# A change to a kernel

A Trainium2 kernel in raw Bass. Each change is traced through the code before it is run; then its result is given, and at the end why.

## The inputs

From the reference program:

~~~python
kernel_name = 'mk_adj_resnorm_d2_adj_r2_90cfc2'
~~~

The reference program's inputs, by name, type and shape:

~~~text
x: float32 [4096, 128]
adj: float32 [4096, 4096]
L0_gnn_x2: float32 [4096, 128]
L0_gnn_eps1: float32 [1]
L0_gnn_eps2: float32 [1]
L0_gnn_W1: float32 [3, 128, 128]
L0_gnn_b1: float32 [3, 128]
L0_gnn_W2: float32 [3, 128, 128]
L0_gnn_b2: float32 [3, 128]
L0_gnn_Wm: float32 [128, 256]
L0_gnn_bm: float32 [128]
L1_gnn_gcn_w: float32 [128, 128]
L1_gnn_gcn_b: float32 [128]
L1_gnn_ln_g: float32 [128]
L1_gnn_ln_b: float32 [128]
L1_gnn_w_in: float32 [128, 512]
L1_gnn_conv_w: float32 [256, 4]
L1_gnn_conv_b: float32 [256]
L1_gnn_w_xp: float32 [256, 40]
L1_gnn_w_dt: float32 [8, 256]
L1_gnn_b_dt: float32 [256]
L1_gnn_A_log: float32 [256, 16]
L1_gnn_D_skip: float32 [256]
L1_gnn_w_out: float32 [256, 128]
~~~

## The kernel

This version passes the check below. Parts that the changes do not touch are left out, as marked.

~~~python
from contextlib import ExitStack
import concourse.bass as bass
from concourse import mybir
F32 = mybir.dt.float32
F32R = mybir.dt.float32r
ALU = mybir.AluOpType
ACT = mybir.ActivationFunctionType
P = 128
N = 4096
D = 128
TILE = 512
TILES = N // TILE
KB = N // P
CH = 4
CHUNKS = KB // CH
CHC = CH * TILE
Q = 4
GROUPS = TILE // 32
RG = TILE // P
# ... lines 20 to 26 left out
def wait(eng, sem, value):
    if not isinstance(value, int) or value > 0:
        eng.wait_ge(sem, value)
# ... lines 30 to 36 stand in the diff
POOL = (1, 3, 5, 7, 9, 11, 13, 15)
POOL_AFTER = 3
SUM_AFTER = 3
LATE = (S - 2, S - 1)
def gnn_mamba(nc, x, adj, x2, eps1, eps2, W1, b1, W2, b2, Wm, bm, gcn_w, gcn_b, ln_g, ln_b, w_in, conv_w,
# ... lines 42 to 44 left out
    with ctx:
        def sem(name):
            return ctx.enter_context(nc.semaphore(name))
        def sb(name, shape, dt=F32, stack=ctx):
            return stack.enter_context(nc.sbuf_tensor(name, shape, dt))
        adjT = nc.dram_tensor("adjT", ((TILES - 1) * CHUNKS * P, CHC), F32, kind="Internal").ap()
        b_dram = nc.dram_tensor("b_dram", (2 * S, TILE), F32, kind="Internal").ap()
        mid = nc.dram_tensor("mid", (N, D), F32, kind="Internal").ap()
        ident = sb("ident", [P, P])
# ... lines 54 to 63 stand in the diff
        w_in_sb = sb("w_in_sb", [P, 2 * DI])
        conv_w_sb = sb("conv_w_sb", [P, H, TAPS])
        conv_b_sb = sb("conv_b_sb", [P, H])
# ... lines 67 to 72 left out
        w_out_sb = sb("w_out_sb", [P, H, D])
        eps_sb = sb("eps_sb", [P, 2])
        bias_sb = sb("bias_sb", [P, 2, LAYERS])
        stats = sb("stats", [P, RG, 6])
# ... lines 77 to 81 left out
        nb = sb("nb", [P, RG])
# ... lines 83 to 88 left out
        res = [sb(f"res{i}", [P, RG, D]) for i in range(2)]
        state = sb("state", [P, S, H])
        xm = sb("xm", [P, KB, D])
        A = ExitStack()
        xh = [sb(f"xh{k}", [P, KB, D], F32R, A) for k in range(2)]
        xl = [sb(f"xl{k}", [P, KB, D], F32R, A) for k in range(2)]
        ah = [sb(f"ah{k}", [P, CHC], F32R, A) for k in range(2)]
        al = [sb(f"al{k}", [P, CHC], F32R, A) for k in range(2)]
        NROWS = 4
        rows = [sb(f"rows{k}", [P, GROUPS, P], F32, A) for k in range(NROWS)]
        at = [sb(f"at{k}", [P, CH, TILE], F32, A) for k in range(2)]
        w_nat = sb("w_nat", [P, 2 * LAYERS + 2, D], F32, A)
        w_T = sb("w_T", [P, 2 * LAYERS + 2, D], F32, A)
        A1 = ExitStack()
        xs = [xm, sb("xs1", [P, KB, D], F32, A1)]
        A1.close()
        hid = [[sb(f"hid{k}_{l}", [P, TILE], F32, A) for l in range(LAYERS + 1)] for k in range(2)]
        ysum = sb("ysum", [P, RG, D], F32, A)
        xn = sb("xn", [P, RG, D], F32, A)
        A.close()
        B = ExitStack()
        NADJ = 4
        adjc = [sb(f"adjc{k}", [P, CH, TILE], F32, B) for k in range(NADJ)]
        sel = sb("sel", [P, 2 * S], F32R, B)
# ... lines 113 to 119 stand in the diff
        sz = [sb(f"sz{k}", [P, RG, DI], F32, B) for k in range(2)]
        sp_a = sb("sp_a", [P, H, TILE], F32, B)
        sp_r = sb("sp_r", [P, H, TILE], F32, B)
        dt_ = [sb(f"dt{k}", [P, H, TILE], F32, B) for k in range(2)]
        dtu = [sb(f"dtu{k}", [P, H, TILE], F32, B) for k in range(2)]
        bc = [sb(f"bc{k}", [P, TILE], F32R, B) for k in range(2)]
        NDA, NPR, NHS = 4, 4, 4
        LAG = 4
        dA = [sb(f"dA{k}", [P, H, 1 + TILE], F32, B) for k in range(NDA)]
        dBuV = [sb(f"dBuV{k}", [P, H, 1 + TILE], F32, B) for k in range(2)]
        dBuP = [sb(f"dBuP{k}", [P, H, 1 + TILE], F32, B) for k in range(2)]
        hs = [sb(f"hs{k}", [P, H, 1 + TILE], F32, B) for k in range(NHS)]
        pr = [sb(f"pr{k}", [P, H, TILE], F32, B) for k in range(NPR)]
        skip = sb("skip", [P, H, TILE], F32, B)
        yg = sb("yg", [P, RG, DI], F32, B)
        y = sb("y", [P, H, TILE], F32, B)
        b_sb = [sb(f"b_sb{k}", [P, 2, TILE], F32, B) for k in range(2)]
        b_rows = sb("b_rows", [S, TILE], F32, B)
        o_n = sb("o_n", [P, RG, D], F32, B)
        B.close()
        yT = ctx.enter_context(nc.psum_tensor("yT", [P, 2 * TILE], F32))
        turned0 = at + adjc + at
        bank = [yT[:, 0:TILE], yT[:, TILE:]]
        bank += [ctx.enter_context(nc.psum_tensor(f"bank{i}", [P, TILE], F32)) for i in range(2, 8)]
# ... lines 144 to 146 left out
        accB, M0, M1 = bank[7], bank[2], bank[3]
        O = bank[4][:, :].rearrange("p (g d) -> p g d", g=RG)
        M0g = M0[:, :].rearrange("p (g d) -> p g d", g=RG)
        weights_in = sem("weights_in")
        consts_set = sem("consts_set")
        XP = 4
        x_in = [sem(f"x_in{k}") for k in range(2 * XP)]
        x_high, x_low = sem("x_high"), sem("x_low")
        weights_turned, weights_T_ready = sem("weights_turned"), sem("weights_T_ready")
# ... lines 156 to 162 stand in the diff
        layer_product, layer_out = sem("layer_product"), sem("layer_out")
        stacks_merged = sem("stacks_merged")
# ... lines 165 to 171 stand in the diff
        engines_through = sem("engines_through")
        x1_in = sem("x1_in")
        x1_tile_in = [sem(f"x1_tile_in{k}") for k in range(2)]
# ... lines 175 to 181 stand in the diff
        conv_summed, z_product = sem("conv_summed"), sem("z_product")
        u_ready, gate_ready = sem("u_ready"), sem("gate_ready")
        bcdt_product, bcdt_high, bcdt_low = sem("bcdt_product"), sem("bcdt_high"), sem("bcdt_low")
# ... lines 185 to 208 left out
        ring = [it for n in range(S + 2) for it in (("B", n), ("C", n - 2))
                if (it[0] == "B" and n < S and n not in POOL_B) or (it[0] == "C" and n >= 2 and n - 2 not in C_IN_O)]
# ... lines 211 to 214 left out
            return (n - nB(n) + NVB * par) % 2
        def pool_slot(n, par):
# ... lines 217 to 222 stand in the diff
        block = ctx.enter_context(nc.Block())
        def load_rows(eng, quads, it, c):
            for q in quads:
                src = adj[bass.ds(it * TILE, TILE), TILE * c + P * q:TILE * c + P * q + P].rearrange("(g i) c -> i g c", g=GROUPS)
                eng.dma_start(rows[c % NROWS][32 * q:32 * q + 32, :, :], src).then_inc(rows_in[c % NROWS], 16)
        @block.sync
        def _(sp):
# ... lines 230 to 240 left out
            def stage_a(it, store):
                for c in range(CHUNKS):
                    sp.wait_ge(chunk_turned, CHUNKS * it + c + 1)
                    if store:
                        sp.dma_start(adjT[bass.ds(((it - 1) * CHUNKS + c) * P, P), :],
                                     at[c % 2][:, :, :].rearrange("p m t -> p (m t)")).then_inc(chunk_stored[c % 2], 16)
# ... lines 247 to 254 left out
            for k in range(2):
                sp.wait_ge(chunk_stored[k], 16 * ((TILES - 1) * CHUNKS // 2 + 1))
            sp.sem_inc(engines_through, 1)
            for c in range(NROWS, CHUNKS):
                sp.wait_ge(chunk_turned, CHUNKS * TILES + c - NROWS + 1)
                load_rows(sp, range(Q), 0, c)
            def load_adj(a, chunks):
                for c in chunks:
                    if isinstance(a, int) and a == 1 and c < NADJ:
                        sp.wait_ge(chunk_multiplied, CHUNKS * TILES + c + 3)
                    wait(sp, adjT_multiplied, CHUNKS * (a - 1) + c - NADJ + 1)
                    sp.dma_start(adjc[c % NADJ][:, :, :].rearrange("p m t -> p (m t)"),
                                 adjT[bass.ds(((a - 1) * CHUNKS + c) * P, P), :]).then_inc(adjT_in[c % NADJ], 16)
            def load_res(b, par):
                wait(sp, projected, b - 1)
                sp.dma_start(res[par][:, :, :], mid[bass.ds(b * TILE, TILE), :].rearrange("(g p) d -> p g d", g=RG))\
                    .then_inc(x1_tile_in[par], 16)
# ... lines 272 to 292 left out
        def _(pool):
            nc.gpsimd.memset(w_xp_sb[:, :, :], 0.0).then_inc(consts_set, 1)
            nc.gpsimd.memset(w_dt_sb[:, :], 0.0).then_inc(consts_set, 1)
            pool.wait_ge(consts_set, 2)
            loads = []
            def load(dst, src):
                loads.append(dst)
                pool.dma_start(dst, src).then_inc(weights_in, 16)
            for k in range(2):
                pool.wait_ge(x_in[k], 16)
            load(w_nat[:, 0:LAYERS, :], W1.rearrange("l o d -> o l d"))
            load(w_nat[:, LAYERS:2 * LAYERS, :], W2.rearrange("l o d -> o l d"))
            load(w_nat[:, 2 * LAYERS:, :].rearrange("p k d -> p (k d)"), Wm)
            for k, b in enumerate((b1, b2)):
                for l in range(LAYERS):
                    load(bias_sb[:, k, l:l + 1], b[l].rearrange("(p o) -> p o", o=1))
# ... lines 309 to 315 stand in the diff
            load(w_in_sb[:, :], w_in)
            load(conv_w_sb[:, :, :], conv_w.rearrange("(h p) k -> p h k", h=H))
            for at_ in (2 * S, 6 * S):
                load(w_dt_sb[at_:at_ + R, :], w_dt)
            load(A_sb[:, :, :], A_log.rearrange("(h p) s -> p h s", h=H))
            load(w_out_sb[:, :, :], w_out.rearrange("(h p) d -> p h d", h=H))
            for h in range(H):
                for dst, src in ((conv_b_sb, conv_b), (b_dt_sb, b_dt), (D_sb, D_skip)):
                    load(dst[:, h:h + 1], src.rearrange("(h p o) -> h p o", h=H, o=1)[h])
            v = w_xp.rearrange("(h p) j -> p h j", h=H)
            for half in range(2):
                load(w_xp_sb[:, :, 4 * S * half:4 * S * half + 2 * S], v[:, :, R:])
                load(w_xp_sb[:, :, 4 * S * half + 2 * S:4 * S * half + 2 * S + R], v[:, :, 0:R])
            assert len(loads) == WLOADS, len(loads)
            nc.gpsimd.memset(ident[:, :], 0.0).then_inc(consts_set, 1)
            pool.wait_ge(consts_set, 3)
            nc.gpsimd.affine_select(out=ident[:, :], in_=ident[:, :], compare_op=ALU.not_equal, fill=1.0, base=0,
                                    pattern=[[-1, P]], channel_multiplier=1).then_inc(consts_set, 1)
            nc.gpsimd.memset(neg_half[:, :], -0.5).then_inc(consts_set, 1)
# ... lines 335 to 342 stand in the diff
            def norm(it):
                pool.wait_ge(a_var_eps, it + 1)
                nc.gpsimd.tensor_tensor(rs[:, :], ve[:, :], neg_half[:, :], ALU.pow).then_inc(a_inv_dev, 1)
                pool.wait_ge(a_inv_dev, it + 1)
                nc.gpsimd.tensor_tensor(nb[:, :], mr[:, :], rs[:, :], ALU.mult).then_inc(a_mean_scaled, 1)
                pool.wait_ge(x1_normed, RG * (it + 1))
                pool.dma_start(mid[bass.ds(it * TILE, TILE), :].rearrange("(g p) d -> p g d", g=RG), xn[:, :, :])\
                    .then_inc(x1_stored, 16)
# ... lines 351 to 360 stand in the diff
            norm(TILES - 1)
            pool.wait_ge(x1_in, 16 * TILES)
            pool.sem_inc(engines_through, 1)
            def front_rs(a):
# ... lines 365 to 367 left out
                nc.gpsimd.tensor_tensor(nb[:, :], mr[:, :], rs[:, :], ALU.mult).then_inc(f_mean_scaled, 1)
            def front_dt(a, par, step):
                if step == 0:
                    pool.wait_ge(sp_error, a + 1)
                    nc.gpsimd.tensor_tensor(sp_r[:, :, :], sp_r[:, :, :], sp_a[:, :, :], ALU.subtract)\
                        .then_inc(sp_corrected, 1)
                elif step == 1:
                    pool.wait_ge(sp_corrected, a + 1)
                    pool.wait_ge(sp_log, a + 1)
                    nc.gpsimd.tensor_tensor(dt_[par][:, :, :], dt_[par][:, :, :], sp_r[:, :, :], ALU.add).then_inc(dt_ready, 1)
# ... lines 378 to 386 left out
            def window(b, par, tail, front):
                for n in range(S):
                    if n in POOL_B:
                        pair = nB(n) // 2
                        pool.wait_ge(b_in[pair % 2], 16 * (NPB // 4 * b + pair // 2 + 1))
                        wait(pool, scanned, S * b + (n - POOL_AFTER if n >= POOL_AFTER else -1) + 1)
# ... lines 393 to 415 left out
        def _(act):
# ... lines 417 to 424 left out
            def hi(it, c):
                n = CHUNKS * it + c
                act.wait_ge(chunk_turned, n + 1)
                wait(act, chunk_multiplied, n - 1)
                nc.scalar.activation(ah[c % 2][:, :], at[c % 2][:, :, :].rearrange("p m t -> p (m t)"), ACT.Copy)\
                    .then_inc(chunk_high, 1)
# ... lines 431 to 440 left out
            def norm_apply(it):
                act.wait_ge(a_mean_scaled, it + 1)
                wait(act, x1_stored, 16 * it)
                for q in range(RG):
                    nc.scalar.activation(xn[:, q, :], ysum[:, q, :], ACT.Identity, bias=nb[:, q:q + 1], scale=rs[:, q:q + 1])\
                        .then_inc(x1_normed, 1)
# ... lines 447 to 462 left out
            nc.scalar.activation(eps_sb[:, :], eps_sb[:, :], ACT.Identity, bias=2.0).then_inc(small_prep, 1)
# ... lines 464 to 472 left out
            with act.Fori(3, TILES - 1) as it:
# ... lines 474 to 483 left out
            act.wait_ge(small_prep, 2)
            nc.scalar.activation(A_sb[:, :, :], A_sb[:, :, :], ACT.Copy, scale=-1.0).then_inc(small_prep, 1)
# ... lines 486 to 492 stand in the diff
            nc.scalar.activation(w_dth[:, :], w_dt_sb[:, :], ACT.Copy).then_inc(w_dt_parts, 1)
            def front_ax(a):
                act.wait_ge(ax1_summed, a + 1)
                wait(act, gcn_product, a)
# ... lines 497 to 509 stand in the diff
                wait(act, z_product, H * a)
                nc.scalar.activation(hT[:, 0:TAPS - 1], hT[:, TILE:TILE + TAPS - 1], ACT.Copy).then_inc(history_kept, 1)
                act.wait_ge(history_kept, a + 1)
                nc.scalar.activation(hT[:, TAPS - 1:], M1[:, :], ACT.Identity, bias=ln_b_sb[:, :], scale=ln_g_sb[:, :])\
                    .then_inc(h_ready, 1)
            def front_silu(a, par):
                wait(act, y_gated, a - 1)
                for h, m in enumerate((M0, M1)):
                    act.wait_ge(conv_summed, H * a + h + 1)
                    nc.scalar.activation(u[par][:, h, :], m[:, :], ACT.Silu, bias=conv_b_sb[:, h:h + 1]).then_inc(u_ready, 1)
                for h, m in enumerate((M0, M1)):
# ... lines 521 to 524 left out
            def front_bc(a, par):
                act.wait_ge(bcdt_product, a + 1)
                wait(act, C_spread, S * (a - 1))
                nc.scalar.activation(bc[par][:, :], M0[:, :], ACT.Copy).then_inc(bcdt_high, 1)
                nc.scalar.activation(b_rows[:, :], M0[0:S, :], ACT.Copy).then_inc(b_rows_ready, 1)
                act.wait_ge(b_rows_ready, a + 1)
                act.dma_start(b_dram[S * par:S * par + S, :], b_rows[:, :]).then_inc(b_stored, 16)
            def front_sp(a, par, step):
                if step == 0:
                    act.wait_ge(dt_product, H * (a + 1))
                    wait(act, dt_ready, a)
                    for h, m in enumerate((M1, M0)):
                        nc.scalar.activation(sp_a[:, h, :], m[:, :], ACT.Abs, bias=b_dt_sb[:, h:h + 1]).then_inc(sp_abs_relu, 1)
                        nc.scalar.activation(sp_r[:, h, :], m[:, :], ACT.Relu, bias=b_dt_sb[:, h:h + 1]).then_inc(sp_abs_relu, 1)
                else:
# ... lines 540 to 542 left out
                    nc.scalar.activation(dtu[par][:, :, :], sp_a[:, :, :], ACT.Identity, bias=1.0).then_inc(sp_one_plus, 1)
                    act.wait_ge(sp_one_plus, a + 1)
                    nc.scalar.activation(dt_[par][:, :, :], dtu[par][:, :, :], ACT.Ln).then_inc(sp_log, 1)
            def skip_term(b, par):
                wait(act, summed, S * (b - 1) + 1)
# ... lines 548 to 550 left out
            def tail_copy(b):
                for h in range(H):
                    act.wait_ge(y_turned, H * b + h + 1)
                    if h == 0:
                        wait(act, projected, b)
                    nc.scalar.activation(y[:, h, :], bank[h], ACT.Copy).then_inc(y_ready, 1)
            def load_B(b, par, pair):
                if pair == 0:
                    act.wait_ge(b_stored, 16 * (b + 1))
                wait(act, dBu_by_pool, NPB * b + 2 * pair - 2)
# ... lines 561 to 563 left out
            def window(b, par, tail, front, adj_):
                for n in range(S + (0 if front else LAG)):
# ... lines 566 to 570 left out
                    if n < S:
                        if n == 0:
                            act.wait_ge(dt_ready, b + 1)
                        wait(act, scanned, S * b + n - NDA + 1)
# ... lines 575 to 578 left out
                    for k in range(first, S if n == S - 1 else min(first + 1, S - 1)):
# ... lines 580 to 582 left out
                        wait(act, scanned, S * b + same[-2] + 1)
                        wait(act, state_kept, S * (b - 1) + k + 1)
# ... lines 585 to 614 left out
            def tail_norm(b):
                act.wait_ge(o_mean_scaled, b + 1)
                wait(act, out_stored, 16 * b)
# ... lines 618 to 633 left out
            with act.Fori(0, 2) as i:
# ... lines 635 to 641 left out
        def _(dve):
            def x_lo(part):
                blocks = slice(XB * part, XB * (part + 1))
                for k in range(2):
                    dve.wait_ge(x_high, 2 * part + k + 1)
                    nc.vector.tensor_tensor(xl[k][:, blocks, :], xs[k][:, blocks, :], xh[k][:, blocks, :], ALU.subtract)\
                        .then_inc(x_low, 1)
            def transpose(it, c):
                n = CHUNKS * it + c
                dve.wait_ge(rows_in[c % NROWS], 16 * Q * (CHUNKS // NROWS * it + c // NROWS + 1))
# ... lines 652 to 658 stand in the diff
                for j in range(2):
                    src = rows[c % NROWS][:, half * j:half * j + half, :]
                    into = turned0[c] if isinstance(it, int) and it == TILES else at[c % 2]
                    dst = into[:, :, 32 * half * j:32 * half * (j + 1)]
                    last = nc.vector.transpose(dst.rearrange("p m (g i) -> p g m i", i=32),
                                               src.rearrange("p g (i m) -> p g m i", i=32))
                last.then_inc(chunk_turned, 1)
            def lo(it, c):
                n = CHUNKS * it + c
                dve.wait_ge(chunk_high, n + 1)
                wait(dve, chunk_multiplied, n - 1)
# ... lines 670 to 682 stand in the diff
                last.then_inc(a_stats, 1)
                dve.wait_ge(a_stats, it + 1)
                nc.vector.tensor_copy(stat_in[:, :], stats[:, 0, 0:1])
                for q in range(RG):
                    last = nc.vector.bn_aggr(mv[:, q, :], stats[:, q, :])
                last.then_inc(a_mean_var, 1)
                dve.wait_ge(a_mean_var, it + 1)
                nc.vector.tensor_scalar(mr[:, :], mv[:, :, 0], -1.0, 0.0, ALU.mult, ALU.add)
                nc.vector.tensor_scalar(ve[:, :], mv[:, :, 1], EPS, 0.0, ALU.add, ALU.add).then_inc(a_var_eps, 1)
            def stage_a(it, mlp, norm):
                for c in range(CHUNKS):
# ... lines 694 to 702 stand in the diff
                    if norm and c == 1:
                        norm_stats(it - 2)
            stage_a(0, False, False)
# ... lines 706 to 711 left out
            with dve.Fori(3, TILES) as it:
                stage_a(it, True, True)
            transpose(TILES, 0)
            lo(TILES - 1, CHUNKS - 1)
# ... lines 716 to 722 left out
            for c in range(3, CHUNKS):
                transpose(TILES, c)
            dve.wait_ge(x1_normed, RG * TILES)
# ... lines 726 to 734 stand in the diff
                for q in range(RG):
                    last = nc.vector.bn_aggr(mv[:, q, :], stats[:, q, :])
                last.then_inc(f_mean_var, 1)
                dve.wait_ge(f_mean_var, a + 1)
                nc.vector.tensor_scalar(mr[:, :], mv[:, :, 0], -1.0, 0.0, ALU.mult, ALU.add)
                nc.vector.tensor_scalar(ve[:, :], mv[:, :, 1], EPS, 0.0, ALU.add, ALU.add).then_inc(f_var_eps, 1)
            def front_bclo(a, par):
                dve.wait_ge(bcdt_high, a + 1)
                low = slice(4 * S, P)
                nc.vector.tensor_tensor(bc[par][low, :], M0[low, :], bc[par][low, :], ALU.subtract).then_inc(bcdt_low, 1)
            def front_spd(a, par):
                dve.wait_ge(sp_one_plus, a + 1)
                nc.vector.scalar_tensor_tensor(sp_a[:, :, :], dtu[par][:, :, :], -1.0, sp_a[:, :, :], ALU.add, ALU.subtract)\
                    .then_inc(sp_error, 1)
            def tail_gate(b, par):
                dve.wait_ge(summed, S * (b + 1))
                dve.wait_ge(gate_ready, 2 * b + 2)
                nc.vector.tensor_tensor(yg[:, :, :].rearrange("p q d -> p (q d)"), yT[:, :],
                                        sz[par][:, :, :].rearrange("p q d -> p (q d)"), ALU.mult).then_inc(y_gated, 1)
            def tail_stats(b, par):
# ... lines 755 to 765 left out
                nc.vector.tensor_scalar(ve2[:, :], mv2[:, :, 1], EPS, 0.0, ALU.add, ALU.add).then_inc(o_var_eps, 1)
            def window(b, par, tail, front):
                for n in range(S + 2):
                    if n < S and n not in POOL_B:
# ... lines 770 to 772 left out
                        wait(dve, scanned, S * b + n - 1)
                        nc.vector.tensor_tensor(dBuV[dve_slot(n, par)][:, :, 1:], dtu[par][:, :, :],
                                                spread_bank("B", n)[:, :].unsqueeze(1).to_broadcast([P, H, TILE]), ALU.mult)\
                            .then_inc(dBu_by_dve, 1)
                    k = n - 1
                    if 0 <= k < S:
# ... lines 779 to 783 left out
                        wait(dve, state_kept, S * b + k - NHS + 1)
                        wait(dve, C_multiplied, S * b + k - NHS + 1)
                        dve.wait_ge(start_set, S * b + k + 1)
                        flat = [a[:, :, :].rearrange("p h t -> p (h t)") for a in (hs[k % NHS], dA[k % NDA], dBu(k, par))]
                        nc.vector.tensor_tensor_scan(flat[0], flat[1], flat[2], zero[:, :], ALU.mult, ALU.add)\
                            .then_inc(scanned, 1)
                    k = n - 2
                    if k >= 0:
                        dve.wait_ge(C_spread, S * b + k + 1)
                        dve.wait_ge(scanned, S * b + k + 1)
                        wait(dve, summed, S * b + k - NPR + 1)
# ... lines 795 to 800 stand in the diff
                        if n == AT['dve_bc']:
                            front_bclo(b + 1, 1 - par)
# ... lines 803 to 810 stand in the diff
            nc.vector.tensor_tensor(w_dtl[:, :], w_dt_sb[:, :], w_dth[:, :], ALU.subtract).then_inc(w_dt_parts, 1)
            front_g(0)
# ... lines 813 to 816 left out
            nc.vector.tensor_tensor(sp_r[:, :, :], sp_r[:, :, :], sp_a[:, :, :], ALU.subtract).then_inc(sp_corrected, 1)
            dve.wait_ge(sp_corrected, 1)
            dve.wait_ge(sp_log, 1)
            nc.vector.tensor_tensor(dt_[0][:, :, :], dt_[0][:, :, :], sp_r[:, :, :], ALU.add).then_inc(dt_ready, 1)
# ... lines 821 to 825 left out
            with dve.Fori(0, 2) as i:
# ... lines 827 to 830 left out
            tail_gate(TILES - 1, 1)
            tail_stats(TILES - 1, 1)
        @block.tensor
        def _(pe):
# ... lines 835 to 841 stand in the diff
                    if isinstance(it, int) and it == 0 and CH * c % XB == 0:
                        pe.wait_ge(x_low, 2 * (CH * c // XB) + k + 1)
                    for m in range(CH):
                        b = CH * c + m
                        cols = slice(m * TILE, (m + 1) * TILE)
                        for j, (w, v) in enumerate(((xh[k], ah), (xl[k], ah), (xh[k], al))):
                            last = mm(acc[k][:, :], w[:, b, :], v[c % 2][:, cols], start=(b == 0 and j == 0),
                                      stop=(b == KB - 1 and j == 2))
                    if c == CHUNKS - 1:
                        last.then_inc(ax_summed[k], 1)
                        if k == 1:
                            pe.wait_ge(ax_summed[1], it + 1)
                            pe.sem_inc(chunk_multiplied, 1)
                    elif k == 1:
                        last.then_inc(chunk_multiplied, 1)
            def layer(it, l):
                for k in range(2):
# ... lines 859 to 863 left out
                    mm(lay[k][:, :], w_T[:, LAYERS * k + l, :], hid[k][l][:, :], start=True, stop=True).then_inc(layer_product, 1)
# ... lines 865 to 871 left out
            def weights():
                pe.wait_ge(weights_in, 16 * WLOADS)
                pe.wait_ge(consts_set, 4)
# ... lines 875 to 877 left out
                for h in range(H):
                    nc.tensor.transpose(bank[7][:, P * h:P * h + P], w_in_sb[:, P * h:P * h + P], ident[:, :]).then_inc(w_in_turned, 1)
# ... lines 880 to 897 left out
            def adj_tile0(blocks):
                for b in blocks:
                    c, m = b // CH, b % CH
                    if m == 0:
                        pe.wait_ge(chunk_turned, CHUNKS * TILES + c + 1)
# ... lines 903 to 906 left out
                    elif m == CH - 1:
                        last.then_inc(chunk_multiplied, 1)
# ... lines 909 to 914 left out
            def adj_blocks(a, b0, b1):
                for b in range(b0, b1):
                    c, m = b // CH, b % CH
                    if m == 0:
                        pe.wait_ge(adjT_in[c % NADJ], 16 * (CHUNKS // NADJ * (a - 1) + c // NADJ + 1))
                    if b == 0:
                        wait(pe, ax1_ready, a)
                    last = mm(accB[:, :], xm[:, b, :], adjc[c % NADJ][:, m, :], start=(b == 0), stop=(b == KB - 1))
# ... lines 923 to 926 left out
                    elif m == CH - 1:
                        last.then_inc(adjT_multiplied, 1)
# ... lines 929 to 938 stand in the diff
                    last = nc.tensor.transpose(M1[:, P * q:P * q + P], hn[:, q, :], ident[:, :])
                last.then_inc(h_turned, 1)
            def front_xc(a, j0, j1):
                for j in range(j0, j1):
# ... lines 943 to 949 stand in the diff
            def front_z(a, h):
                m = (M0, M1)[h]
                pe.wait_ge(u_ready, H * a + h + 1)
                for j in range(2):
                    q = 2 * h + j
                    last = mm(m[:, DI * j:DI * j + DI], hT[:, TAPS - 1 + P * q:TAPS - 1 + P * q + P], w_in_sb[:, DI:],
                              start=True, stop=True)
                last.then_inc(z_product, 1)
            def front_dbc(a, par):
                pe.wait_ge(gate_ready, 2 * a + 2)
                pe.wait_ge(u_ready, H * (a + 1))
                for h in range(H):
                    last = mm(M0[:, :], w_xp_sb[:, h, :], u[par][:, h, :], start=(h == 0), stop=(h == 1))
                last.then_inc(bcdt_product, 1)
            def front_dtp(a, par):
                pe.wait_ge(bcdt_low, a + 1)
                pe.wait_ge(b_rows_ready, a + 1)
                for h, m in enumerate((M1, M0)):
                    mm(m[:, :], w_dth[:, P * h:P * h + P], bc[par][:, :], start=True, stop=False)
                    mm(m[:, :], w_dtl[:, P * h:P * h + P], bc[par][:, :], start=False, stop=True).then_inc(dt_product, 1)
            def bank_free(b, kind, n):
                i = ring.index((kind, n))
                (k, m), bb = (ring[i - 2], b) if i >= 2 else (ring[i - 2], b - 1)
                if k == "B":
                    wait(pe, dBu_by_dve, NVB * bb + m - nB(m) + 1)
                else:
                    wait(pe, C_multiplied, S * bb + m + 1)
            def spread_B(b, n, par):
# ... lines 978 to 980 left out
                mm(spread_bank("B", n)[:, :], sel[:, n:n + 1].to_broadcast([P, P]), bc[par][:, :], start=True, stop=True).then_inc(B_spread, 1)
            def spread_C(b, n, par):
                if n not in C_IN_O:
                    bank_free(b, "C", n)
                elif n == C_IN_O[0]:
                    wait(pe, o_normed, RG * (b - 1))
                else:
                    pe.wait_ge(C_multiplied, S * b + C_IN_O[C_IN_O.index(n) - 1] + 1)
                mm(spread_bank("C", n)[:, :], sel[:, S + n:S + n + 1].to_broadcast([P, P]), bc[par][:, :], start=True, stop=True).then_inc(C_spread, 1)
# ... lines 990 to 994 left out
            def sum_skip(b):
                pe.wait_ge(skip_ready, H * (b + 1))
                wait(pe, y_ready, H * b)
# ... lines 998 to 1010 left out
            def tail_out(b, par, groups, then):
                if groups[0] == 0:
                    pe.wait_ge(y_ready, H * (b + 1))
                    wait(pe, o_normed, RG * b)
# ... lines 1015 to 1017 left out
                for q in groups:
                    mm(O[:, q, :], ident[:, :], res[par][:, q, :], start=True, stop=False)
                    for h in range(H):
                        last = mm(O[:, q, :], y[:, h, P * q:P * q + P], w_out_sb[:, h, :], start=False, stop=(h == 1))
                if groups[-1] == RG - 1:
                    last.then_inc(projected, 1)
            def window(b, par, tail, front, adj_):
                for n in range(S + 1):
                    if n % 2 and n + 1 < S:
                        spread_B(b, n + 1, par)
                    if tail and n == 0:
                        for k in LATE:
# ... lines 1030 to 1035 stand in the diff
                        if front:
                            front_tr(b + 1)
                    if n == SUM_AFTER:
# ... lines 1039 to 1041 left out
                    if tail and 0 <= n - AT['pe_out'] < 2:
                        half = RG // 2 * (n - AT['pe_out'])
                        tail_out(b - 1, 1 - par, range(half, half + RG // 2), True)
                    if adj_ and n < S and n != AT['pe_tr']:
                        adj_blocks(b + 2, sum(PLAN[:n]), sum(PLAN[:n + 1]))
                    if front:
                        front_xc(b + 1, sum(CONV[:n]), sum(CONV[:n + 1]))
                        if n == AT['pe_z']:
                            front_z(b + 1, 0)
                            front_z(b + 1, 1)
                        if n == AT['pe_dbc']:
                            front_dbc(b + 1, 1 - par)
                        if n == AT['pe_dt']:
                            front_dtp(b + 1, 1 - par)
                    if tail and n == AT['pe_turn']:
# ... lines 1057 to 1061 left out
                    if front and n == S:
                        spread_B(b + 1, 0, 1 - par)
            pe.wait_ge(w_taps_ready, H)
            pe.wait_ge(w_dt_parts, 2)
            def fill(k):
                adj_blocks(1, sum(FILL[:k]), sum(FILL[:k + 1]))
# ... lines 1068 to 1075 stand in the diff
            front_z(0, 1)
            fill(5)
            front_dbc(0, 0)
            fill(6)
# ... lines 1080 to 1082 left out
            fill(7)
            fill(8)
            window(0, 0, False, True, True)
            window(1, 1, True, True, True)
            with pe.Fori(0, 2) as i:
# ... lines 1088 to 1114 left out
~~~

## The check

Each version is built for the chip and then run in the instruction-level simulator with its race detector on. The run must end, and the outputs must be finite and agree with the reference within bounds. A version can fail by a data race, a semaphore race, a deadlock, NaN or inf, wrong values, a read of memory that it has not written, or a refusal by the build. The simulator fills memory that was never written with NaN and refuses most reads of bytes that still belong to an earlier tile.

## Change 1, to the kernel above

~~~diff
--- before.py
+++ after.py
@@ -30,7 +30,7 @@
 AT = dict(pool_rs=3, pool_tail_rs=12, pool_dt=13, act_hn=4, act_hT=5, act_silu=9, act_bc=11,
           act_sp=12, act_exp=13, act_tail=14, dve_g=1, dve_bc=9, dve_sp=12, dve_gate=1, dve_tail=11, pe_tr=3,
           pe_z=7, pe_dbc=8, pe_dt=10, pe_turn=2, pe_out=9, act_b0=14, act_b1=2, act_b2=5, act_b3=9, act_ax=15, act_g=0, act_start=1, act_skip=2, act_y=4)
-FILL = (1, 6, 1, 0, 0, 0, 2, 10, 12)
+FILL = (1, 1, 6, 1, 0, 0, 2, 9, 12)
 CONV = (0, 0, 0, 0, 3, 3, 2, 0, 0, 0, 0, 0, 0, 0, 0, 0)
 PLAN = (2, 4, 4, 1, 1, 0, 2, 1, 2, 1, 1, 3, 3, 2, 3, 2)
 C_IN_O = (0, 2, 4, 6)
@@ -54,10 +54,9 @@
         neg_half = sb("neg_half", [P, RG])
         eps_ln = sb("eps_ln", [P, RG])
         zero = sb("zero", [P, 1])
-        ones = sb("ones", [P, P])
         neg_one = sb("neg_one", [P, RG])
         gcn_w_sb = sb("gcn_w_sb", [P, D])
-        gcn_b_sb = sb("gcn_b_sb", [P, D])
+        gcn_b_sb = sb("gcn_b_sb", [P, 1])
         bm_sb = sb("bm_sb", [P, D])
         ln_g_sb = sb("ln_g_sb", [P, 1])
         ln_b_sb = sb("ln_b_sb", [P, 1])
@@ -113,7 +112,7 @@
         w_dth = sb("w_dth", [P, DI], F32R, B)
         w_dtl = sb("w_dtl", [P, DI], F32R, B)
         axT = sb("axT", [P, TILE], F32, B)
-        g = sb("g", [P, RG, D], F32, B)
+        gT = sb("gT", [P, TILE], F32, B)
         hn = sb("hn", [P, RG, D], F32, B)
         hT = sb("hT", [P, TAPS - 1 + TILE], F32, B)
         u = [sb(f"u{k}", [P, H, TILE], F32, B) for k in range(2)]
@@ -156,7 +155,7 @@
         rows_in = [sem(f"rows_in{k}") for k in range(NROWS)]
         chunk_turned = sem("chunk_turned")
         chunk_stored = [sem(f"chunk_stored{k}") for k in range(2)]
-        chunk_high, chunk_low = sem("chunk_high"), sem("chunk_low")
+        chunk_high, chunk_low, low_by_pool = sem("chunk_high"), sem("chunk_low"), sem("low_by_pool")
         chunk_multiplied = sem("chunk_multiplied")
         ax_summed = [sem(f"ax_summed{k}") for k in range(2)]
         layer_in = [sem(f"layer_in{k}") for k in range(2)]
@@ -165,7 +164,7 @@
         bm_added, x_added = sem("bm_added"), sem("x_added")
         a_stats, a_mean_var = sem("a_stats"), sem("a_mean_var")
         a_var_eps, a_inv_dev, a_mean_scaled = sem("a_var_eps"), sem("a_inv_dev"), sem("a_mean_scaled")
-        x1_normed, x1_stored, x_tile_in = sem("x1_normed"), sem("x1_stored"), sem("x_tile_in")
+        x1_normed, x1_stored, x_tile_in, x_last_in = sem("x1_normed"), sem("x1_stored"), sem("x_tile_in"), sem("x_last_in")
         small_prep = sem("small_prep")
         w_in_turned, w_in_tapped = sem("w_in_turned"), sem("w_in_tapped")
         w_taps_turned, w_taps_ready = sem("w_taps_turned"), sem("w_taps_ready")
@@ -175,7 +174,7 @@
         adjT_in = [sem(f"adjT_in{k}") for k in range(NADJ)]
         adjT_multiplied = sem("adjT_multiplied")
         ax1_summed, ax1_ready = sem("ax1_summed"), sem("ax1_ready")
-        gcn_product, gcn_relu = sem("gcn_product"), sem("gcn_relu")
+        gcn_product, gcn_relu, g_turned = sem("gcn_product"), sem("gcn_relu"), sem("g_turned")
         f_stats, f_mean_var, f_var_eps, f_inv_dev = sem("f_stats"), sem("f_mean_var"), sem("f_var_eps"), sem("f_inv_dev")
         f_mean_scaled, f_normed = sem("f_mean_scaled"), sem("f_normed")
         h_turned, history_kept, h_ready = sem("h_turned"), sem("history_kept"), sem("h_ready")
@@ -217,6 +216,15 @@
             return (nB(n) + NPB * par) % 2
         def dBu(n, par):
             return dBuP[pool_slot(n, par)] if n in POOL_B else dBuV[dve_slot(n, par)]
+        def wait_low(eng, it, c):
+            if c < 0:
+                it, c = it - 1, c + CHUNKS
+            if isinstance(it, int) and it <= 0:
+                wait(eng, chunk_low, c + 1 if it == 0 else 0)
+            elif c == 0:
+                eng.wait_ge(low_by_pool, it)
+            else:
+                eng.wait_ge(chunk_low, (CHUNKS - 1) * it + c + 1)
         def stage_a_over(eng):
             eng.wait_ge(engines_through, 3)
             eng.wait_ge(ax1_summed, 1)
@@ -309,7 +317,7 @@
             load(eps_sb[:, 0:1], eps1.partition_broadcast(P))
             load(eps_sb[:, 1:2], eps2.partition_broadcast(P))
             load(bm_sb[:, :], bm.partition_broadcast(P))
-            load(gcn_b_sb[:, :], gcn_b.partition_broadcast(P))
+            load(gcn_b_sb[:, :], gcn_b.rearrange("(p o) -> p o", o=1))
             load(gcn_w_sb[:, :], gcn_w)
             load(ln_g_sb[:, :], ln_g.rearrange("(p o) -> p o", o=1))
             load(ln_b_sb[:, :], ln_b.rearrange("(p o) -> p o", o=1))
@@ -335,8 +343,7 @@
             nc.gpsimd.memset(eps_ln[:, :], EPS).then_inc(consts_set, 1)
             nc.gpsimd.memset(neg_one[:, :], -1.0).then_inc(consts_set, 1)
             nc.gpsimd.memset(zero[:, :], 0.0).then_inc(consts_set, 1)
-            nc.gpsimd.memset(ones[:, :], 1.0).then_inc(consts_set, 1)
-            pool.wait_ge(consts_set, 9)
+            pool.wait_ge(consts_set, 8)
             def load_res(it, par):
                 pool.dma_start(res[par][:, :, :], x[bass.ds(it * TILE, TILE), :].rearrange("(g p) d -> p g d", g=RG))\
                     .then_inc(x_tile_in, 16)
@@ -351,10 +358,23 @@
                 pool.wait_ge(x1_stored, 16 * it + 16)
                 pool.dma_start(xm[:, bass.ds(it * CH, CH), :].rearrange("p m d -> p (m d)"),
                                mid[bass.ds(it * TILE, TILE), :].rearrange("(p m) d -> p (m d)", m=CH)).then_inc(x1_in, 16)
+            def low_first(it):
+                n = CHUNKS * it
+                pool.wait_ge(chunk_high, n + 1)
+                pool.wait_ge(chunk_multiplied, n - 1)
+                nc.gpsimd.tensor_tensor(al[0][:, :], at[0][:, :, :].rearrange("p m t -> p (m t)"), ah[0][:, :], ALU.subtract)\
+                    .then_inc(low_by_pool, 1)
             load_res(0, 0)
-            with pool.Fori(0, TILES - 1) as it:
-                norm(it)
-                load_res(it + 1, 0)
+            low_first(1)
+            low_first(2)
+            norm(0)
+            load_res(1, 0)
+            with pool.Fori(3, TILES) as it:
+                low_first(it)
+                norm(it - 2)
+                load_res(it - 1, 0)
+            pool.dma_start(res[1][:, :, :], x[(TILES - 1) * TILE:, :].rearrange("(g p) d -> p g d", g=RG)).then_inc(x_last_in, 16)
+            norm(TILES - 2)
             pool.wait_ge(chunk_multiplied, TILES * CHUNKS)
             nc.gpsimd.memset(state[:, :, :], 0.0).then_inc(zeroed, 1)
             nc.gpsimd.memset(hT[:, :], 0.0).then_inc(zeroed, 1)
@@ -486,7 +506,7 @@
             act.wait_ge(small_prep, 3)
             act.wait_ge(zeroed, 2)
             act.wait_ge(chunk_multiplied, TILES * CHUNKS)
-            act.wait_ge(consts_set, 9)
+            act.wait_ge(consts_set, 8)
             for at_ in (0, 4 * S):
                 for blk in (slice(at_, at_ + 32), slice(at_ + 32, at_ + 64)):
                     nc.scalar.activation(sel[blk, :], ident[blk, at_:at_ + 32], ACT.Copy).then_inc(selectors_ready, 1)
@@ -497,13 +517,12 @@
                 nc.scalar.activation(axT[:, :], accB[:, :], ACT.Copy).then_inc(ax1_ready, 1)
             def front_relu(a):
                 act.wait_ge(gcn_product, a + 1)
-                wait(act, f_normed, RG * a)
-                nc.scalar.activation(g[:, :, :], M0g, ACT.Relu).then_inc(gcn_relu, 1)
+                nc.scalar.activation(gT[:, :], M0[:, :], ACT.Relu, bias=gcn_b_sb[:, :]).then_inc(gcn_relu, 1)
             def front_hn(a):
                 act.wait_ge(f_mean_scaled, a + 1)
                 wait(act, h_turned, a)
                 for q in range(RG):
-                    nc.scalar.activation(hn[:, q, :], g[:, q, :], ACT.Identity, bias=nb[:, q:q + 1],
+                    nc.scalar.activation(hn[:, q, :], M0g[:, q, :], ACT.Identity, bias=nb[:, q:q + 1],
                                          scale=rs[:, q:q + 1]).then_inc(f_normed, 1)
             def front_hT(a):
                 act.wait_ge(h_turned, a + 1)
@@ -652,7 +671,7 @@
                 if isinstance(it, int) and it == TILES and c >= 2:
                     dve.wait_ge(chunk_multiplied, CHUNKS * TILES + (c - 5 if c > 5 else 0))
                 else:
-                    wait(dve, chunk_low, n - 1)
+                    wait_low(dve, it, c - 2)
                     if not (isinstance(it, int) and it == 0):
                         dve.wait_ge(chunk_stored[c % 2], 16 * (CHUNKS // 2 * (it - 1) + c // 2 + 1))
                 half = GROUPS // 2
@@ -670,13 +689,17 @@
                 nc.vector.tensor_tensor(al[c % 2][:, :], at[c % 2][:, :, :].rearrange("p m t -> p (m t)"),
                                         ah[c % 2][:, :], ALU.subtract).then_inc(chunk_low, 1)
             def norm_stats(it):
+                last_one = isinstance(it, int) and it == TILES - 1
                 dve.wait_ge(stacks_merged, it + 1)
                 wait(dve, x1_normed, RG * it)
                 nc.vector.tensor_tensor(ysum[:, :, :], mrg, bm_sb[:, :].unsqueeze(1).to_broadcast([P, RG, D]), ALU.add)\
                     .then_inc(bm_added, 1)
                 dve.wait_ge(bm_added, it + 1)
-                dve.wait_ge(x_tile_in, 16 * it + 16)
-                nc.vector.tensor_tensor(ysum[:, :, :], ysum[:, :, :], res[0][:, :, :], ALU.add).then_inc(x_added, 1)
+                if last_one:
+                    dve.wait_ge(x_last_in, 16)
+                else:
+                    dve.wait_ge(x_tile_in, 16 * it + 16)
+                nc.vector.tensor_tensor(ysum[:, :, :], ysum[:, :, :], res[1 if last_one else 0][:, :, :], ALU.add).then_inc(x_added, 1)
                 dve.wait_ge(x_added, it + 1)
                 for q in range(RG):
                     last = nc.vector.bn_stats(stats[:, q, :], ysum[:, q, :])
@@ -694,9 +717,9 @@
                     transpose(it, c)
                     if not mlp and c == 0:
                         x_lo(0)
-                    if c > 0:
+                    if c > 1 or c > 0 and not mlp:
                         lo(it, c - 1)
-                    elif mlp:
+                    elif c == 0 and mlp:
                         lo(it - 1, CHUNKS - 1)
                     if not mlp and c % 2 and c < CHUNKS - 1:
                         x_lo((c + 1) // 2)
@@ -726,9 +749,9 @@
             dve.sem_inc(engines_through, 1)
             dve.wait_ge(zeroed, 2)
             def front_g(a):
-                dve.wait_ge(gcn_relu, a + 1)
-                for q in range(RG):
-                    last = nc.vector.bn_stats(stats[:, q, :], g[:, q, :])
+                dve.wait_ge(g_turned, a + 1)
+                for q in range(RG):
+                    last = nc.vector.bn_stats(stats[:, q, :], M0g[:, q, :])
                 last.then_inc(f_stats, 1)
                 dve.wait_ge(f_stats, a + 1)
                 nc.vector.tensor_copy(stat_in[:, :], stats[:, 0, 0:1])
@@ -795,6 +818,8 @@
                         nc.vector.tensor_tensor(pr[k % NPR][:, :, :], hs[k % NHS][:, :, 1:],
                                                 spread_bank("C", k)[:, :].unsqueeze(1).to_broadcast([P, H, TILE]), ALU.mult)\
                             .then_inc(C_multiplied, 1)
+                    if tail and n == AT['dve_gate']:
+                        tail_gate(b - 1, 1 - par)
                     if front:
                         if n == AT['dve_g']:
                             front_g(b + 1)
@@ -803,8 +828,6 @@
                         if n == AT['dve_sp']:
                             front_spd(b + 1, 1 - par)
                     if tail:
-                        if n == AT['dve_gate']:
-                            tail_gate(b - 1, 1 - par)
                         if n == AT['dve_tail']:
                             tail_stats(b - 1, 1 - par)
             dve.wait_ge(w_dt_parts, 1)
@@ -835,7 +858,7 @@
             mm = nc.tensor.matmul
             def chunk(it, c):
                 n = CHUNKS * it + c
-                pe.wait_ge(chunk_low, n + 1)
+                wait_low(pe, it, c)
                 for k in range(2):
                     if c == 0:
                         wait(pe, layer_in[k], it)
@@ -929,10 +952,12 @@
             def front_gcn(a):
                 pe.wait_ge(ax1_ready, a + 1)
                 wait(pe, sp_abs_relu, 4 * a)
-                for q in range(RG):
-                    mm(M0g[:, q, :], axT[:, P * q:P * q + P], gcn_w_sb[:, :], start=True, stop=False)
-                    last = mm(M0g[:, q, :], ones[0:1, :], gcn_b_sb[0:1, :], start=False, stop=True)
-                last.then_inc(gcn_product, 1)
+                mm(M0[:, :], gcn_w_sb[:, :], axT[:, :], start=True, stop=True).then_inc(gcn_product, 1)
+            def front_gtr(a):
+                pe.wait_ge(gcn_relu, a + 1)
+                for q in range(RG):
+                    last = nc.tensor.transpose(M0g[:, q, :], gT[:, P * q:P * q + P], ident[:, :])
+                last.then_inc(g_turned, 1)
             def front_tr(a):
                 pe.wait_ge(f_normed, RG * (a + 1))
                 for q in range(RG):
@@ -943,7 +968,6 @@
                     h, k = j // TAPS, j % TAPS
                     if j == 0:
                         pe.wait_ge(h_ready, a + 1)
-                        pe.wait_ge(gcn_relu, a + 1)
                     last = mm((M0, M1)[h][:, :], w_cv_sb[:, h, k, :], hT[:, k:k + TILE], start=(k == 0), stop=(k == TAPS - 1))
                     if k == TAPS - 1:
                         last.then_inc(conv_summed, 1)
@@ -1030,6 +1054,8 @@
                             sum_state(b - 1, k)
                     if front and not tail and n == 0:
                         front_gcn(b + 1)
+                    if front and n == (0 if tail else 1):
+                        front_gtr(b + 1)
                     if n == AT['pe_tr']:
                         if adj_:
                             adj_blocks(b + 2, sum(PLAN[:n]), sum(PLAN[:n + 1]))
@@ -1068,8 +1094,10 @@
             fill(0)
             front_gcn(0)
             fill(1)
+            front_gtr(0)
+            fill(2)
             front_tr(0)
-            fill(2)
+            fill(3)
             front_xc(0, 0, TAPS)
             front_xc(0, TAPS, H * TAPS)
             front_z(0, 0)
~~~

### Trace

1. Hunks in order.
   - FILL changes.
   - `ones` goes and `gcn_b_sb` becomes [P, 1].
   - `g` [P, RG, D] becomes `gT` [P, TILE].
   - New semaphores: `low_by_pool`, `x_last_in`, `g_turned`.
   - New helper `wait_low`.
   - The `gcn_b` load changes form.
   - `consts_set` goes from 9 to 8 on pool and act.
   - Pool gains `low_first` (writes `al[0]`, reads `at[0]`, `ah[0]`), and its norm loop is re-peeled with the last x tile in `res[1]`.
   - Act `front_relu` writes `gT` with a bias; `front_hn` reads `M0g`.
   - DVE: `transpose` uses `wait_low`, `norm_stats` has a last case, `stage_a` skips `lo(it, 0)`, `front_g` reads `M0g`, `tail_gate` moves earlier.
   - PE: `chunk` uses `wait_low`, `front_gcn` is one matmul, `front_gtr` is new, `front_xc` loses a wait, and the prologue changes.

2. FILL. The old sum is 1+6+1+0+0+0+2+10+12 = 32 and the new one 1+1+6+1+0+0+2+9+12 = 32 = KB. The new prologue calls fill(0) to fill(3), then fill(5) onward. Index 4 shows no call, but FILL[4] = 0, so every block 0..31 is issued once, in order.

3. Constants. Pool increments `consts_set` for w_xp, w_dt, ident, affine_select, neg_half, eps_ln, neg_one and zero: 8. Both printed waits for 9 become 8. The load count is unchanged, so the `WLOADS` assert holds. `gT` is 2048 bytes per partition, as `g` was; `ones` frees 512 bytes. Space shrinks, and the relative overlap of stacks A and B is unchanged.

4. GCN arithmetic. `mm(M0[:, :], gcn_w_sb[:, :], axT[:, :], start=True, stop=True)` gives gcn_w.T @ axT, that is [out feature, t], 512 fp32 columns: one bank. The Trainium skill's TensorE page allows a 512-column moving operand. The bias belongs to the output feature, now the partition, so `bias=gcn_b_sb[:, :]` as [P, 1] is right. The Relu follows the bias, as before. Transposing `gT[:, P*q:P*q+P]` into `M0g[:, q, :]` restores [t, feature], which `bn_stats` and `front_hn` expect.

5. M0 (bank 2) hazards. Does the transpose overwrite M0 during the Relu read? `pe.wait_ge(gcn_relu, a + 1)` closes that. DVE reads after `g_turned`, incremented by the last transpose; the skill states that matmuls complete in program order. Act reads M0 in `front_hn` after `f_mean_scaled`, which follows `f_var_eps`, which follows `f_stats`, so act and DVE do not share the bank. `front_xc` loses its `gcn_relu` wait, but `h_ready` follows `h_turned`, which follows `f_normed`, so the act reads of M0 are over before conv writes it.

6. `gT` reuse. The dropped `f_normed` wait guarded `g`. Now `front_relu(a)` waits for `gcn_product` a+1, from a matmul issued after `front_gtr(a-1)` on PE, with in-order completion. In addition PE passed `h_ready` for a-1 in between. The write is ordered.

7. Can the window deadlock? In window 0 (no tail) PE issues `front_gcn(1)` at n = 0 and `front_gtr(1)` at n = 1; act does the Relu at n = 2 (`act_g=0` is for the windows with a tail), and DVE's `front_g(1)` at n = 1 waits after its own scan of k = 0. Before gtr, PE issues only `spread_B(b, 2)`, whose bank comes from the previous window. Act at n = 0 waits for `dt_ready` and `scanned` 16*b-3, both from earlier work. With a tail, PE runs the LATE sums, then gtr at n = 0. `front_gcn` for those windows lies in left-out lines; the old Relu at act n = 0 needed it as well. DVE now runs `tail_gate` before `front_g`; it waits for `summed` S*b, completed by LATE sums that precede gtr on PE. No cycle appears.

8. `wait_low` counts. Tile 0: DVE makes 8 lows. Each later tile makes 7 on DVE (c = 1..7) and 1 on pool. For it = 1, c = 1 the ordinal is 9; the formula gives 7+1+1 = 9. For it = 7, c = 7 it gives 49+8 = 57 = 8+49. For c = 0 pool's ordinal is `it`. `transpose(it, 2)` waits for `low_by_pool` >= it; `transpose(1, 0)` maps to (0, 6), value 7; `transpose(8, 0)` to (7, 6), value 56; `transpose(8, 1)` to 57. All match.

9. `lo` calls. With mlp, c = 1 skips `lo(it, 0)`, c = 0 does the previous tile's chunk 7, c = 2..7 do 1..6. With mlp false (tile 0), c = 1 still does chunk 0. No chunk is lost or doubled.

10. `low_first` hazards. At it = 1 it waits for `chunk_high` 9 and `chunk_multiplied` 7, so chunk (0, 6), the last reader of `al[0]`, is finished. At it = 7 the values are 57 and 55. `at[0]` was turned before the high part, and its next writer waits for `low_by_pool`. `ah[0]` and `al[0]` are rewritten for c = 2 after `chunk_multiplied` 8*it+1, and PE's chunk 0 itself waited for pool. Both operands and the output are in SBUF, with no PSUM, so GpSimd is legal.

11. Pool order. It runs low 1, low 2, norm 0, then low it, norm it-2 for it = 3..7, then norm 6 and norm 7. Could norm(it-2) block low_first(it+1) in a cycle? It needs DVE's stats at (it, c = 1) and act's `norm_apply`. DVE's `norm_stats(it-1)` at (it+1, 1) already requires `x1_normed` RG*(it-1) before chunk (it+1, 2) is turned, so act must apply it before that chunk's high part. Act's exact slot is in left-out lines; nothing printed makes a cycle.

12. Residual tiles. Loads into `res[0]` are tiles 0, 1, then 2..6: seven, so `norm_stats(6)` waiting for 112 is exact. Each load follows `norm` of the tile before it, after DVE read the buffer. Tile 7 goes to `res[1]`, unused before in stage A, under its own `x_last_in`. A stage-B load of `res[1]` comes from SP; its call site is left out, though it reads `mid`, and the earlier `res[0]` load needed an end-of-stage guard too.

13. Weighing. The riskiest new access is pool's write of `al[0]`, closed by `pool.wait_ge(chunk_multiplied, n - 1)` and by PE's `low_by_pool` wait; next is the shared M0 bank, closed by `gcn_relu`, `g_turned` and `h_ready`. What remains open sits in unprinted placement. The forecast is a pass.

Verdict before the run: it passes the check (chance of passing: 83 in 100).

### Result

The version passed the check. It also gave the right result on a Trainium2 chip.

## Why change 1 passed

A near version failed with a semaphore race:

~~~text
SemaphoreRace: DVE (I-3329) waits for semaphore $141 x_tile_in >= 112, which can be met by Pool (I-743) (incremented it to 112) and also by Pool (I-746) (incremented it to 128): on hardware the wait may pass after either.
~~~

From that version to this one:

~~~diff
--- before.py
+++ after.py
@@ -165,5 +165,5 @@
         a_stats, a_mean_var = sem("a_stats"), sem("a_mean_var")
         a_var_eps, a_inv_dev, a_mean_scaled = sem("a_var_eps"), sem("a_inv_dev"), sem("a_mean_scaled")
-        x1_normed, x1_stored, x_tile_in = sem("x1_normed"), sem("x1_stored"), sem("x_tile_in")
+        x1_normed, x1_stored, x_tile_in, x_last_in = sem("x1_normed"), sem("x1_stored"), sem("x_tile_in"), sem("x_last_in")
         small_prep = sem("small_prep")
         w_in_turned, w_in_tapped = sem("w_in_turned"), sem("w_in_tapped")
@@ -374,5 +374,5 @@
                 norm(it - 2)
                 load_res(it - 1, 0)
-            load_res(TILES - 1, 1)
+            pool.dma_start(res[1][:, :, :], x[(TILES - 1) * TILE:, :].rearrange("(g p) d -> p g d", g=RG)).then_inc(x_last_in, 16)
             norm(TILES - 2)
             pool.wait_ge(chunk_multiplied, TILES * CHUNKS)
@@ -696,5 +696,8 @@
                     .then_inc(bm_added, 1)
                 dve.wait_ge(bm_added, it + 1)
-                dve.wait_ge(x_tile_in, 16 * it + 16)
+                if last_one:
+                    dve.wait_ge(x_last_in, 16)
+                else:
+                    dve.wait_ge(x_tile_in, 16 * it + 16)
                 nc.vector.tensor_tensor(ysum[:, :, :], ysum[:, :, :], res[1 if last_one else 0][:, :, :], ALU.add).then_inc(x_added, 1)
                 dve.wait_ge(x_added, it + 1)
~~~

The near version broke at the last residual load. Pool loads tile 0, tile 1, then tiles 2..6 on `x_tile_in`, reaching 16, 32, then 48..112. Each load after the first follows `norm` of the preceding tile, whose `x1_normed` wait means DVE has already passed its wait on the preceding load, so one load is in flight at a time.

Tile 7 is different. Its load is issued before `norm(TILES - 2)`, so it can be in flight together with tile 6's. The near version put it on the same counter with `load_res(TILES - 1, 1)`. Its message has DVE waiting for 112, which Pool's increment to 112 or its increment to 128 can meet.

The deciding rule is the message's, and the Trainium skill's DMA page agrees: two DMAs in flight that share a semaphore may fill each other's count, and the engines finish independently. DVE could then have added `res[0]` before tile 6 had landed.

This version closes it with `.then_inc(x_last_in, 16)` and `dve.wait_ge(x_last_in, 16)`. The `x_tile_in` counter stops at 112, so `16 * it + 16` for tile 6 has one meaning. The separate buffer `res[1]` alone did not protect the count.

The trace in hindsight. The forecast was right. Step 12 decided it: seven loads give 112, and tile 7 has its own `x_last_in`; it did not say that the two loads overlap, and step 13 ranked other accesses as riskier.

Step 7 is false in "PE issues only `spread_B(b, 2)`": at n = 0 of `window(0, 0, False, True, True)`, `adj_blocks(2, 0, 2)` also runs between `front_gcn(1)` and `front_gtr(1)`, as PLAN[0] = 2.

Left-out lines carry part of step 5 (`front_rs`), step 7 (ring bank, tail-window `front_gcn`), step 9 (tiles 1 and 2), step 11 (act's slot) and step 12 (SP's call site). The pass settles these doubts for the simulator; the chip's right result supports them.

To carry over. When a prefetch is moved ahead of the step that used to separate it from the previous load, check whether both DMAs can be in flight on one semaphore; a second buffer does not make the shared count unambiguous.
